# A change to a kernel

A Trainium2 kernel in raw Bass. Each change is traced through the code before it is run; then its result is given, and at the end why.

## The inputs

From the reference program:

~~~python
kernel_name = 'mk_dlrm_tower_d1_rec_r8_fd3d3f'
~~~

The reference program's inputs, by name, type and shape:

~~~text
dense_ctx: float32 [2048, 16]
ids: int32 [2048, 32]
tbl_0: float32 [1000, 64]
tbl_1: float32 [1000, 64]
tbl_2: float32 [1250, 64]
tbl_3: float32 [12500, 64]
tbl_4: float32 [1250, 64]
tbl_5: float32 [125000, 64]
tbl_6: float32 [125000, 64]
tbl_7: float32 [12500, 64]
tbl_8: float32 [12500, 64]
tbl_9: float32 [1250, 64]
tbl_10: float32 [1000, 64]
tbl_11: float32 [1250, 64]
tbl_12: float32 [1250, 64]
tbl_13: float32 [1250, 64]
tbl_14: float32 [12500, 64]
tbl_15: float32 [125000, 64]
tbl_16: float32 [1250, 64]
tbl_17: float32 [1250, 64]
tbl_18: float32 [1250, 64]
tbl_19: float32 [1000, 64]
tbl_20: float32 [1000, 64]
tbl_21: float32 [12500, 64]
tbl_22: float32 [12500, 64]
tbl_23: float32 [1000, 64]
tbl_24: float32 [12500, 64]
tbl_25: float32 [1000, 64]
tbl_26: float32 [1250, 64]
tbl_27: float32 [1250, 64]
tbl_28: float32 [1250, 64]
tbl_29: float32 [1250, 64]
tbl_30: float32 [1250, 64]
tbl_31: float32 [1250, 64]
W_top1: float32 [512, 512]
b_top1: float32 [512]
W_top2: float32 [512, 256]
b_top2: float32 [256]
W_top3: float32 [256, 1]
L0_rec_kernel: float32 [64, 496, 64]
~~~

## The kernel

This version passes the check below.

~~~python
from contextlib import ExitStack
import concourse.bass as bass
from concourse import mybir
F32 = mybir.dt.float32
F32R = mybir.dt.float32r
I32 = mybir.dt.int32
ALU = mybir.AluOpType
ACT = mybir.ActivationFunctionType
P = 128
BATCH, FIELDS, E = 2048, 32, 64
PAIRS = FIELDS * (FIELDS - 1) // 2
DENSE, H1, H2 = 16, 512, 256
CHUNK = 512
CHUNKS = BATCH // CHUNK
SUBS = CHUNK // P
GROUPS = FIELDS // 2
ROW_SLOTS = 4
SPLIT_SLOTS = 4
PROD_SLOTS = 4
STAGE_SLOTS = 3
STAGE_UNITS = 2
AHEAD = 5
DOUBLED_AHEAD = 2
EARLY_FIELDS = 11
KT = H1 // P
OT = H1 // P
HT = H2 // P
SEL_ROWS = 32
LAST_ROWS = SEL_ROWS - DENSE // 4
def plan_units():
    units = []
    for g in range(1, GROUPS):
        if g % 2:
            units.append(("diag", g // 2))
        units += [("full", a, g) for a in range(g)]
    return units
UNITS = plan_units()
NU = len(UNITS)
STAGES = NU // STAGE_UNITS
UNIT_AT = {u: n for n, u in enumerate(UNITS)}
def sum_plan():
    return [(n, x) for n, u in enumerate(UNITS) for x in range(1 if u[0] == "diag" else 2)]
SUMS = sum_plan()
PER_TILE = 4 * SEL_ROWS // 2
def pairs_of(n, x):
    u = UNITS[n]
    if u[0] == "diag":
        return [(4 * u[1], 4 * u[1] + 1), (4 * u[1] + 2, 4 * u[1] + 3)]
    return [(2 * u[1], 2 * u[2] + x), (2 * u[1] + 1, 2 * u[2] + x)]
def last_unit_of(f):
    if f % FIELDS == 0:
        return -1
    return UNIT_AT[("diag", f // 4)] if f % 4 == 1 else UNIT_AT[("full", f // 2 - 1, f // 2)]
def plan_events():
    events, f = [], AHEAD
    for n in range(NU):
        events.append(("unit", n))
        due = last_unit_of(f - SPLIT_SLOTS) + (1 if f > EARLY_FIELDS else 0)
        if f < FIELDS + AHEAD and due <= n and not late_pair(f, n):
            events.append(("prep", f))
            f += 1
    return events + [("prep", f) for f in range(f, FIELDS + AHEAD)]
def late_pair(f, n):
    return f >= FIELDS and n <= UNIT_AT[("full", (f - FIELDS) // 2, GROUPS - 1)] + 1
EVENTS = plan_events()
def plan_sums_at():
    at, issued = [], 0
    for kind, n in EVENTS:
        ready = sum(s[0] <= n - 2 for s in SUMS) if kind == "unit" else 0
        todo = []
        while ready - issued >= 4:
            todo += range(issued, issued + 4)
            issued += 4
        if kind == "unit" and issued < sum(s[0] <= n - PROD_SLOTS + 1 for s in SUMS):
            todo += range(issued, ready)
            issued = ready
        at.append(todo)
    return at, list(range(issued, len(SUMS)))
SUMS_AT, SUMS_LEFT = plan_sums_at()
def stage_target(n):
    return min(STAGES, 6 + 2 * n)
FIRST_STAGES = 6
STAGE_COLS = STAGE_UNITS * 2 * P
GROUP_OF = [2 * u[1] + 1 if u[0] == "diag" else u[2] for u in UNITS]
Z_LOADS = 5
MLP_LOADS = 2 + 4 + (CHUNKS - 1) * Z_LOADS
def tower_kernel(nc, ids, dense_t, k_units, w1, b1, w2, b2, w3, tables, y_out):
    ctx = ExitStack()
    with ctx:
        def sb(name, shape, dt=F32):
            return ctx.enter_context(nc.sbuf_tensor(name, shape, dt))
        def ps(name, shape):
            return ctx.enter_context(nc.psum_tensor(name, shape, F32))
        def sem(name):
            return ctx.enter_context(nc.semaphore(name))
        kw_at = -(-nc.sbuf_base // 32) * 32
        kw = sb("kw", [P, NU * 2 * P], F32R)
        x_pair = sb("x_pair", [P, GROUPS - 1, CHUNK])
        x_diag = sb("x_diag", [P, CHUNK])
        x_high = sb("x_high", [P, SPLIT_SLOTS, CHUNK], F32R)
        x_low = sb("x_low", [P, SPLIT_SLOTS, CHUNK], F32R)
        prod = sb("prod", [P, PROD_SLOTS, 2, CHUNK])
        rows = sb("rows", [P, ROW_SLOTS, SUBS, 2, E])
        k_raw_at = -(-nc.sbuf_base // 32) * 32
        k_raw = sb("k_raw", [P, STAGE_SLOTS, STAGE_UNITS * 2 * P])
        idx = sb("idx", [P, 2, FIELDS // 2 * SUBS], I32)
        ident = sb("ident", [P, P])
        sel = sb("sel", [P, 2 * SEL_ROWS])
        b1_sb = sb("b1_sb", [P, OT])
        b2_sb = sb("b2_sb", [P, HT])
        w3_sb = sb("w3_sb", [P, HT])
        z_out = nc.alloc_sbuf_tensor_at("z_out", [P, CHUNK], F32, offset=k_raw_at)
        taken = [kw_at]
        def over_kw(name, shape):
            t = nc.alloc_sbuf_tensor_at(name, shape, F32, offset=taken[0])
            n = 4
            for d in shape[1:]:
                n *= d
            taken[0] += n
            return t
        z_in = over_kw("z_in", [P, CHUNKS, KT, CHUNK])
        w1_sb = over_kw("w1_sb", [P, KT, H1])
        w2_sb = over_kw("w2_sb", [P, OT, H2])
        units_under_loads = -(-(taken[0] - kw_at) // (2 * P * 4))
        h1_sb = over_kw("h1_sb", [P, OT, CHUNK])
        h2_sb = over_kw("h2_sb", [P, HT, CHUNK])
        y_sb = over_kw("y_sb", [1, BATCH])
        assert taken[0] - kw_at <= NU * 2 * P * 4
        z_dram = nc.dram_tensor("z_scratch", [CHUNKS, KT, P, CHUNK], F32, kind="Internal").ap()
        t_ps = [ps(f"t_ps{i}", [P, 2, CHUNK]) for i in range(2)]
        z_ps = [ps(f"z_ps{i}", [P, CHUNK]) for i in range(2)]
        xt_ps = [ps(f"xt_ps{i}", [P, CHUNK]) for i in range(2)]
        idx_landed = [sem(f"idx_landed{i}") for i in range(2)]
        rows_landed = [sem(f"rows_landed{i}") for i in range(ROW_SLOTS)]
        k_landed = [sem(f"k_landed{i}") for i in range(STAGE_SLOTS)]
        small_landed = sem("small_landed")
        zeros_set = sem("zeros_set")
        ident_set = sem("ident_set")
        sel_zeros_set = sem("sel_zeros_set")
        sel_set = sem("sel_set")
        field_turn = sem("field_turn")
        rows_doubled = sem("rows_doubled")
        xt_ready = sem("xt_ready")
        x_copied = sem("x_copied")
        x_ready = sem("x_ready")
        k_high = sem("k_high")
        k_ready = sem("k_ready")
        t_ready = sem("t_ready")
        prod_ready = sem("prod_ready")
        prod_used = sem("prod_used")
        z_copied = sem("z_copied")
        z_stored = sem("z_stored")
        mlp_landed = sem("mlp_landed")
        z_last_landed = sem("z_last_landed")
        h1_summed = sem("h1_summed")
        h1_ready = sem("h1_ready")
        h2_summed = sem("h2_summed")
        h2_ready = sem("h2_ready")
        y_summed = sem("y_summed")
        y_ready = sem("y_ready")
        y_stored = sem("y_stored")
        block = ctx.enter_context(nc.Block())
        @block.sync
        def _(sp):
            def load_idx(c, half):
                sp.dma_start(idx[:, half, :], ids[c, half]).then_inc(idx_landed[half], 16)
            for half in range(2):
                load_idx(0, half)
            for s in range(STAGES):
                slot = s % STAGE_SLOTS
                if s >= STAGE_SLOTS:
                    sp.wait_ge(k_ready, s - STAGE_SLOTS + 1)
                src = k_units[:, s * STAGE_UNITS * 2 * P:(s + 1) * STAGE_UNITS * 2 * P]
                for half in range(2):
                    sp.dma_start(k_raw[64 * half:64 * half + 64, slot, :], src).then_inc(k_landed[slot], 16)
                if s == 4:
                    sp.dma_start(b1_sb[:, :], b1).then_inc(small_landed, 16)
                    sp.dma_start(b2_sb[:, :], b2).then_inc(small_landed, 16)
                    sp.dma_start(w3_sb[:, :], w3).then_inc(small_landed, 16)
            def store_z(c, k):
                sp.wait_ge(z_copied, c * KT + k + 1)
                sp.dma_start(z_dram[c, k], z_out[:, :]).then_inc(z_stored, 16)
            def next_idx(c, half):
                sp.wait_ge(rows_doubled, c * FIELDS + (half + 1) * (FIELDS // 2))
                load_idx(c + 1, half)
            def load_z(c, landed):
                sp.dma_start(z_in[:, c, 0:KT - 1, :], z_dram[c, 0:KT - 1].rearrange("k p b -> p k b")
                             ).then_inc(landed, 16)
                for q in range(4):
                    own = slice(SEL_ROWS * q, SEL_ROWS * q + LAST_ROWS)
                    sp.dma_start(z_in[own, c, KT - 1, :], z_dram[c, KT - 1, own, :]).then_inc(landed, 16)
            with sp.Fori(0, CHUNKS - 1) as c:
                store_z(c, 0)
                next_idx(c, 0)
                store_z(c, 1)
                store_z(c, 2)
                next_idx(c, 1)
                store_z(c, 3)
            store_z(CHUNKS - 1, 0)
            next_idx(CHUNKS - 1, 0)
            store_z(CHUNKS - 1, 1)
            sp.wait_ge(t_ready, (CHUNKS - 1) * NU + units_under_loads)
            sp.wait_ge(z_stored, (CHUNKS - 1) * KT * 16)
            sp.dma_start(w1_sb[:, :, :], w1).then_inc(mlp_landed, 16)
            sp.dma_start(w2_sb[:, :, :], w2).then_inc(mlp_landed, 16)
            for q in range(4):
                sp.dma_start(z_in[SEL_ROWS * q + LAST_ROWS:SEL_ROWS * (q + 1), :, KT - 1, :],
                             dense_t[q * (DENSE // 4):(q + 1) * (DENSE // 4), :].rearrange("d (c b) -> d c b", c=CHUNKS)
                             ).then_inc(mlp_landed, 16)
            for c in range(CHUNKS - 1):
                load_z(c, mlp_landed)
            store_z(CHUNKS - 1, 2)
            store_z(CHUNKS - 1, 3)
            sp.wait_ge(z_stored, CHUNKS * KT * 16)
            load_z(CHUNKS - 1, z_last_landed)
            sp.wait_ge(y_ready, CHUNKS)
            sp.dma_start(y_out, y_sb[:, :]).then_inc(y_stored, 16)
            sp.wait_ge(y_stored, 16)
        @block.gpsimd
        def _(pool):
            nc.gpsimd.memset(ident[:, :], 0.0).then_inc(zeros_set, 1)
            pool.wait_ge(zeros_set, 1)
            nc.gpsimd.affine_select(out=ident[:, :], in_=ident[:, :], compare_op=ALU.not_equal, fill=1.0,
                                    base=0, pattern=[[-1, P]], channel_multiplier=1).then_inc(ident_set, 1)
            def gather(c, f, first):
                half, at = f // (FIELDS // 2), f % (FIELDS // 2)
                if at == 0:
                    pool.wait_ge(idx_landed[half], c * 16 + 16)
                if not first or f >= ROW_SLOTS:
                    pool.wait_ge(xt_ready, c * FIELDS + f - ROW_SLOTS + 1)
                pool.sem_inc(field_turn, 1)
                for t in range(SUBS):
                    nc.gpsimd.indirect_dma_start(
                        out=rows[:, f % ROW_SLOTS, t, 0, :], out_offset=None, in_=tables[f],
                        in_offset=bass.IndirectOffsetOnAxis(ap=idx[:, half, at * SUBS + t:at * SUBS + t + 1], axis=0),
                    ).then_inc(rows_landed[f % ROW_SLOTS], 16)
            for f in range(FIELDS):
                gather(0, f, True)
            with pool.Fori(1, CHUNKS) as c:
                for f in range(FIELDS):
                    gather(c, f, False)
            for f in range(AHEAD + DOUBLED_AHEAD):
                gather(CHUNKS, f, False)
        @block.scalar
        def _(act):
            def double_rows(c, f):
                gathers = (c * (FIELDS // ROW_SLOTS) + f // ROW_SLOTS + 1) * SUBS
                act.wait_ge(rows_landed[f % ROW_SLOTS], gathers * 16)
                nc.scalar.activation(rows[:, f % ROW_SLOTS, :, 1, :], rows[:, f % ROW_SLOTS, :, 0, :],
                                     ACT.Copy).then_inc(rows_doubled, 1)
            def split_high(s):
                act.wait_ge(k_landed[s % STAGE_SLOTS], 32 * (s // STAGE_SLOTS + 1))
                nc.scalar.activation(kw[:, s * STAGE_COLS:(s + 1) * STAGE_COLS], k_raw[:, s % STAGE_SLOTS, :],
                                     ACT.Copy).then_inc(k_high, 1)
            def copy_field(c, f):
                act.wait_ge(xt_ready, c * FIELDS + f + 1)
                xt, g = xt_ps[f % 2], f % FIELDS // 2
                if f % 4 == 2:
                    if f >= AHEAD:
                        act.wait_ge(prod_ready, c * NU + UNIT_AT[("diag", f // 4 - 1)] + 1)
                    act.wait_ge(x_copied, c * FIELDS + f - 1)
                    nc.scalar.activation(x_diag[0:64, :], x_pair[0:64, g - 1, :], ACT.Copy)
                    nc.scalar.activation(x_diag[64:128, :], xt[64:128, :], ACT.Copy)
                side = slice(64, 128) if f % 2 else slice(0, 64)
                if f >= FIELDS:
                    act.wait_ge(prod_ready, c * NU + UNIT_AT[("full", g, GROUPS - 1)] + 1)
                if f % FIELDS == 0:
                    nc.scalar.activation(x_pair[side, g, :], xt[side, :], ACT.Copy).then_inc(x_copied, 1)
                    return
                if g < GROUPS - 1:
                    nc.scalar.activation(x_pair[side, g, :], xt[side, :], ACT.Copy)
                if f >= AHEAD and (f - SPLIT_SLOTS) % FIELDS:
                    act.wait_ge(t_ready, c * NU + last_unit_of(f - SPLIT_SLOTS) + 1)
                nc.scalar.activation(x_high[:, f % SPLIT_SLOTS, :], xt[:, :], ACT.Copy).then_inc(x_copied, 1)
            def copy_z(c, k, first):
                last_sum = min((k + 1) * PER_TILE, len(SUMS)) - 1
                act.wait_ge(prod_used, c * NU + SUMS[last_sum][0] + 1)
                if first and k == 0:
                    act.wait_ge(k_ready, STAGES)
                if not first or k >= 1:
                    act.wait_ge(z_stored, (c * KT + k) * 16)
                nc.scalar.activation(z_out[:, :], z_ps[k % 2][:, :], ACT.Copy).then_inc(z_copied, 1)
            def chunk(c, first):
                staged, issued, copied = FIRST_STAGES, 0, 0
                for todo, (kind, n) in zip(SUMS_AT, EVENTS):
                    if kind == "unit":
                        while first and staged < stage_target(n):
                            split_high(staged)
                            staged += 1
                    else:
                        copy_field(c, n)
                        double_rows(c, n + DOUBLED_AHEAD)
                    if copied < (issued - 1) // PER_TILE:
                        copy_z(c, copied, first)
                        copied += 1
                    issued += len(todo)
                for k in range(copied, KT):
                    copy_z(c, k, first)
            for f in range(DOUBLED_AHEAD):
                double_rows(0, f)
            for s in range(FIRST_STAGES):
                split_high(s)
            for f in range(AHEAD):
                copy_field(0, f)
                double_rows(0, f + DOUBLED_AHEAD)
            chunk(0, True)
            with act.Fori(1, CHUNKS) as c:
                chunk(c, False)
            def relu_1(n, first):
                for o in range(OT):
                    act.wait_ge(h1_summed, n * OT + o + 1)
                    if not first and o == 0:
                        act.wait_ge(h2_summed, n * HT)
                    nc.scalar.activation(h1_sb[:, o, :], t_ps[o // 2][:, o % 2, :], ACT.Relu,
                                         bias=b1_sb[:, o:o + 1]).then_inc(h1_ready, 1)
            def relu_2(n, first):
                for o in range(HT):
                    act.wait_ge(h2_summed, n * HT + o + 1)
                    if not first and o == 0:
                        act.wait_ge(y_summed, n)
                    nc.scalar.activation(h2_sb[:, o, :], z_ps[o][:, :], ACT.Relu,
                                         bias=b2_sb[:, o:o + 1]).then_inc(h2_ready, 1)
            act.wait_ge(small_landed, 48)
            relu_1(0, True)
            relu_2(0, True)
            with act.Fori(1, CHUNKS - 1) as n:
                relu_1(n, False)
                relu_2(n, False)
            relu_1(CHUNKS - 1, False)
            relu_2(CHUNKS - 1, False)
        @block.vector
        def _(dve):
            def split_low(s):
                cols = slice(s * STAGE_COLS, (s + 1) * STAGE_COLS)
                dve.wait_ge(k_high, s + 1)
                nc.vector.tensor_tensor(kw[64:128, cols], k_raw[64:128, s % STAGE_SLOTS, :],
                                        kw[64:128, cols].bitcast(F32), ALU.subtract).then_inc(k_ready, 1)
            def low_part(c, f):
                dve.wait_ge(x_copied, c * FIELDS + f + 1)
                if f % FIELDS == 0:
                    dve.sem_inc(x_ready, 1)
                    return
                slot = f % SPLIT_SLOTS
                nc.vector.tensor_tensor(x_low[:, slot, :], xt_ps[f % 2][:, :], x_high[:, slot, :].bitcast(F32),
                                        ALU.subtract).then_inc(x_ready, 1)
            def multiply(c, n, first):
                dve.wait_ge(t_ready, c * NU + n + 1)
                if not first or n >= PROD_SLOTS:
                    dve.wait_ge(prod_used, c * NU + n - PROD_SLOTS + 1)
                if UNITS[n][0] == "diag":
                    nc.vector.tensor_tensor(prod[:, n % PROD_SLOTS, 0, :], t_ps[n % 2][:, 0, :], x_diag[:, :],
                                            ALU.mult).then_inc(prod_ready, 1)
                else:
                    x_i = x_pair[:, UNITS[n][1]:UNITS[n][1] + 1, :].to_broadcast([P, 2, CHUNK])
                    nc.vector.tensor_tensor(prod[:, n % PROD_SLOTS, :, :], t_ps[n % 2][:, :, :], x_i,
                                            ALU.mult).then_inc(prod_ready, 1)
            def chunk(c, first):
                staged = FIRST_STAGES
                for kind, n in EVENTS:
                    if kind == "unit":
                        while first and staged < stage_target(n):
                            split_low(staged)
                            staged += 1
                        multiply(c, n, first)
                    else:
                        low_part(c, n)
            nc.vector.memset(sel[:, :], 0.0).then_inc(sel_zeros_set, 1)
            dve.wait_ge(sel_zeros_set, 1)
            nc.vector.memset(sel[0:64, SEL_ROWS - 2:SEL_ROWS - 1], 1.0).then_inc(sel_set, 1)
            nc.vector.memset(sel[64:128, SEL_ROWS - 1:SEL_ROWS], 1.0).then_inc(sel_set, 1)
            for s in range(FIRST_STAGES):
                split_low(s)
            for f in range(AHEAD):
                low_part(0, f)
            chunk(0, True)
            with dve.Fori(1, CHUNKS) as c:
                chunk(c, False)
            with dve.Fori(0, CHUNKS) as n:
                dve.wait_ge(y_summed, n + 1)
                nc.vector.tensor_copy(y_sb[0:1, bass.ds(n * CHUNK, CHUNK)], xt_ps[0][0:1, :]).then_inc(y_ready, 1)
        @block.tensor
        def _(pe):
            def transpose(c, f, first):
                pe.wait_ge(rows_doubled, c * FIELDS + f + 1)
                if not first or f >= 2:
                    pe.wait_ge(x_ready, c * FIELDS + f - 1)
                for t in range(SUBS):
                    last = nc.tensor.transpose(xt_ps[f % 2][:, t * P:(t + 1) * P],
                                               rows[:, f % ROW_SLOTS, t, :, :].rearrange("p a e -> p (a e)"),
                                               ident[:, :])
                last.then_inc(xt_ready, 1)
            def contract(c, n, first):
                u = UNITS[n]
                if not first or n >= 2:
                    pe.wait_ge(prod_ready, c * NU + n - 1)
                if n == 0 or GROUP_OF[n] != GROUP_OF[n - 1]:
                    pe.wait_ge(x_ready, c * FIELDS + 2 * GROUP_OF[n] + 2)
                if first and n % STAGE_UNITS == 0:
                    pe.wait_ge(k_ready, n // STAGE_UNITS + 1)
                for x in range(2):
                    k_part = kw[:, (2 * n + x) * P:(2 * n + x + 1) * P]
                    diag = u[0] == "diag"
                    out = t_ps[n % 2][:, 0 if diag else x, :]
                    slot = (4 * u[1] + 1 + 2 * x if diag else 2 * u[2] + x) % SPLIT_SLOTS
                    nc.tensor.matmul(out, k_part, x_high[:, slot, :], start=not (diag and x), stop=False)
                    last = nc.tensor.matmul(out, k_part, x_low[:, slot, :], start=False, stop=not (diag and not x))
                last.then_inc(t_ready, 1)
            def sum_over_e(c, m, first):
                n, x = SUMS[m]
                k, q, r = m // PER_TILE, m % 4, m % PER_TILE // 4
                if m % PER_TILE == 0 and not (first and k < 2):
                    pe.wait_ge(z_copied, c * KT + k - 1)
                if x == 0:
                    pe.wait_ge(prod_ready, c * NU + n + 1)
                mm = nc.tensor.matmul(z_ps[k % 2][SEL_ROWS * q:SEL_ROWS * (q + 1), :],
                                      sel[:, SEL_ROWS - 2 - 2 * r:2 * SEL_ROWS - 2 - 2 * r], prod[:, n % PROD_SLOTS, x, :],
                                      start=r == 0, stop=m + 4 >= len(SUMS) or r == PER_TILE // 4 - 1)
                if m == len(SUMS) - 1 or SUMS[m + 1][0] != n:
                    mm.then_inc(prod_used, 1)
            def chunk(c, first):
                for todo, (kind, n) in zip(SUMS_AT, EVENTS):
                    if kind == "unit":
                        contract(c, n, first)
                    else:
                        transpose(c, n, first)
                    for m in todo:
                        sum_over_e(c, m, first)
                for m in SUMS_LEFT:
                    sum_over_e(c, m, first)
            pe.wait_ge(ident_set, 1)
            pe.wait_ge(sel_set, 2)
            for f in range(AHEAD):
                transpose(0, f, True)
            chunk(0, True)
            with pe.Fori(1, CHUNKS) as c:
                chunk(c, False)
            def layer_1(n, first):
                for o in range(OT):
                    if not first:
                        pe.wait_ge(h1_ready, (n - 1) * OT + o + 1)
                    for k in range(KT):
                        last = nc.tensor.matmul(t_ps[o // 2][:, o % 2, :], w1_sb[:, k, o * P:(o + 1) * P],
                                                z_in[:, n, k, :], start=k == 0, stop=k == KT - 1)
                    last.then_inc(h1_summed, 1)
            def layer_2(n, first):
                pe.wait_ge(h1_ready, (n + 1) * OT)
                for o in range(HT):
                    if not first:
                        pe.wait_ge(h2_ready, (n - 1) * HT + o + 1)
                    for k in range(OT):
                        last = nc.tensor.matmul(z_ps[o][:, :], w2_sb[:, k, o * P:(o + 1) * P], h1_sb[:, k, :],
                                                start=k == 0, stop=k == OT - 1)
                    last.then_inc(h2_summed, 1)
            def layer_3(n, first):
                pe.wait_ge(h2_ready, (n + 1) * HT)
                if not first:
                    pe.wait_ge(y_ready, n)
                for k in range(HT):
                    last = nc.tensor.matmul(xt_ps[0][0:1, :], w3_sb[:, k:k + 1], h2_sb[:, k, :],
                                            start=k == 0, stop=k == HT - 1)
                last.then_inc(y_summed, 1)
            pe.wait_ge(mlp_landed, 16 * MLP_LOADS)
            pe.wait_ge(z_copied, CHUNKS * KT)
            pe.wait_ge(x_ready, CHUNKS * FIELDS + AHEAD)
            pe.wait_ge(small_landed, 48)
            layer_1(0, True)
            layer_1(1, False)
            layer_2(0, True)
            layer_3(0, True)
            with pe.Fori(2, CHUNKS - 1) as n:
                layer_1(n, False)
                layer_2(n - 1, False)
                layer_3(n - 1, False)
            pe.wait_ge(z_last_landed, 16 * Z_LOADS)
            layer_1(CHUNKS - 1, False)
            for n in range(CHUNKS - 2, CHUNKS):
                layer_2(n, False)
                layer_3(n, False)
def kernel(**inputs):
    import numpy as np
    import concourse.bacc as bacc
    from concourse.bass_utils import run_bass_kernel_spmd
    ids = np.asarray(inputs["ids"])
    by_chunk = ids.reshape(CHUNKS, SUBS, P, 2, FIELDS // 2).transpose(0, 3, 2, 4, 1)
    by_chunk = by_chunk.reshape(CHUNKS, 2, P, FIELDS // 2 * SUBS)
    by_chunk = np.concatenate([by_chunk, by_chunk[:1]], axis=0)
    pair_at = {}
    for n, (i, j) in enumerate(zip(*np.triu_indices(FIELDS, k=1))):
        pair_at[int(i), int(j)] = n
    k = np.asarray(inputs["L0_rec_kernel"])
    k_units = np.zeros((E, NU, 2, 2, E), k.dtype)
    for n, u in enumerate(UNITS):
        if u[0] == "diag":
            for x, pair in enumerate(pairs_of(n, 0)):
                k_units[:, n, x, x] = k[:, pair_at[pair]]
        else:
            for x in range(2):
                for y, pair in enumerate(pairs_of(n, x)):
                    k_units[:, n, x, y] = k[:, pair_at[pair]]
    w1 = np.asarray(inputs["W_top1"])
    order = np.zeros((KT, 4, SEL_ROWS), np.int64)
    for m, (n, x) in enumerate(SUMS):
        for y, pair in enumerate(pairs_of(n, x)):
            order[m // PER_TILE, m % 4, 2 * (m % PER_TILE // 4) + y] = pair_at[pair]
    order[KT - 1, :, LAST_ROWS:] = PAIRS + np.arange(DENSE).reshape(4, DENSE // 4)
    def tiles(a, n):
        return np.ascontiguousarray(a.reshape(n, P, -1).transpose(1, 0, 2))
    arrays = {
        "ids": by_chunk,
        "dense_t": np.asarray(inputs["dense_ctx"]).T,
        "k_units": k_units.reshape(E, NU * 2 * P),
        "w1": tiles(w1[order.reshape(-1)], KT),
        "b1": np.asarray(inputs["b_top1"]).reshape(OT, P).T,
        "w2": tiles(np.asarray(inputs["W_top2"]), OT),
        "b2": np.asarray(inputs["b_top2"]).reshape(HT, P).T,
        "w3": np.asarray(inputs["W_top3"]).reshape(HT, P).T,
    }
    arrays |= {f"tbl_{f}": np.asarray(inputs[f"tbl_{f}"]) for f in range(FIELDS)}
    arrays = {name: np.ascontiguousarray(a) for name, a in arrays.items()}
    nc = bacc.Bacc("TRN2", target_bir_lowering=False, num_devices=1)
    ap = {name: nc.dram_tensor(f"{name}_dram", a.shape, mybir.dt.from_np(a.dtype), kind="ExternalInput").ap()
          for name, a in arrays.items()}
    y = nc.dram_tensor("y_dram", (1, BATCH), F32, kind="ExternalOutput").ap()
    tower_kernel(nc, ap["ids"], ap["dense_t"], ap["k_units"], ap["w1"], ap["b1"], ap["w2"], ap["b2"], ap["w3"],
                 [ap[f"tbl_{f}"] for f in range(FIELDS)], y)
    r = run_bass_kernel_spmd(nc, [{f"{name}_dram": a for name, a in arrays.items()}], core_ids=[0])
    return r.results[0]["y_dram"].reshape(BATCH, 1)
~~~

## The check

Each version is built for the chip and then run in the instruction-level simulator with its race detector on. The run must end, and the outputs must be finite and agree with the reference within bounds. A version can fail by a data race, a semaphore race, a deadlock, NaN or inf, wrong values, a read of memory that it has not written, or a refusal by the build. The simulator fills memory that was never written with NaN and refuses most reads of bytes that still belong to an earlier tile.

## Change 1, to the kernel above

~~~diff
--- before.py
+++ after.py
@@ -14,14 +14,16 @@
 CHUNKS = BATCH // CHUNK
 SUBS = CHUNK // P
 GROUPS = FIELDS // 2
-ROW_SLOTS = 4
+ROW_SLOTS = 8
+TWICE_SLOTS = 2
 SPLIT_SLOTS = 4
 PROD_SLOTS = 4
-STAGE_SLOTS = 3
-STAGE_UNITS = 2
+STAGE_SLOTS = 2
 AHEAD = 5
 DOUBLED_AHEAD = 2
-EARLY_FIELDS = 11
+EARLY_FIELDS = 10
+DELAY = 2
+FIRST_STAGES = 6
 KT = H1 // P
 OT = H1 // P
 HT = H2 // P
@@ -36,8 +38,13 @@
     return units
 UNITS = plan_units()
 NU = len(UNITS)
-STAGES = NU // STAGE_UNITS
+UNIT_COLS = [3 * E if u[0] == "diag" else 4 * E for u in UNITS]
+COL_OF = [sum(UNIT_COLS[:n]) for n in range(NU)]
+KW_COLS = sum(UNIT_COLS)
+STAGE_COLS = 8 * E
+STAGES = -(-KW_COLS // STAGE_COLS)
 UNIT_AT = {u: n for n, u in enumerate(UNITS)}
+GROUP_OF = [2 * u[1] + 1 if u[0] == "diag" else u[2] for u in UNITS]
 def sum_plan():
     return [(n, x) for n, u in enumerate(UNITS) for x in range(1 if u[0] == "diag" else 2)]
 SUMS = sum_plan()
@@ -52,17 +59,35 @@
         return -1
     return UNIT_AT[("diag", f // 4)] if f % 4 == 1 else UNIT_AT[("full", f // 2 - 1, f // 2)]
 def plan_events():
-    events, f = [], AHEAD
+    after = {}
+    for f in range(AHEAD, FIELDS + AHEAD):
+        free = last_unit_of(f - SPLIT_SLOTS)
+        g = f // 2 - 1
+        if f < EARLY_FIELDS:
+            at = free
+        elif f < FIELDS:
+            at = UNIT_AT[("full", 0, g)] + (1 if f % 2 == 0 else g // 2)
+        elif f < FIELDS + 2:
+            at = UNIT_AT[("full", 0, GROUPS - 1)] + (3 if f % 2 == 0 else 7)
+        else:
+            at = NU - 1
+        after.setdefault(at, []).append(f)
+    events = []
     for n in range(NU):
-        events.append(("unit", n))
-        due = last_unit_of(f - SPLIT_SLOTS) + (1 if f > EARLY_FIELDS else 0)
-        if f < FIELDS + AHEAD and due <= n and not late_pair(f, n):
-            events.append(("prep", f))
-            f += 1
-    return events + [("prep", f) for f in range(f, FIELDS + AHEAD)]
-def late_pair(f, n):
-    return f >= FIELDS and n <= UNIT_AT[("full", (f - FIELDS) // 2, GROUPS - 1)] + 1
+        events += [("unit", n)] + [("prep", f) for f in after.get(n, [])]
+    return events
 EVENTS = plan_events()
+def plan_vector_events():
+    events = [e for e in EVENTS if e[0] == "unit"]
+    for f in reversed(range(AHEAD, FIELDS + AHEAD)):
+        at = [e for e in EVENTS[:EVENTS.index(("prep", f))] if e[0] == "unit"][-1][1]
+        if f < FIELDS:
+            at = max(at, min(at + DELAY, GROUP_OF.index(f // 2) - 2))
+        elif f < FIELDS + 2:
+            at += DELAY
+        events.insert(events.index(("unit", at)) + 1, ("prep", f))
+    return events
+VECTOR_EVENTS = plan_vector_events()
 def plan_sums_at():
     at, issued = [], 0
     for kind, n in EVENTS:
@@ -77,11 +102,10 @@
         at.append(todo)
     return at, list(range(issued, len(SUMS)))
 SUMS_AT, SUMS_LEFT = plan_sums_at()
+def stages_of(n):
+    return -(-(COL_OF[n] + UNIT_COLS[n]) // STAGE_COLS)
 def stage_target(n):
-    return min(STAGES, 6 + 2 * n)
-FIRST_STAGES = 6
-STAGE_COLS = STAGE_UNITS * 2 * P
-GROUP_OF = [2 * u[1] + 1 if u[0] == "diag" else u[2] for u in UNITS]
+    return min(STAGES, FIRST_STAGES + 2 * n)
 Z_LOADS = 5
 MLP_LOADS = 2 + 4 + (CHUNKS - 1) * Z_LOADS
 def tower_kernel(nc, ids, dense_t, k_units, w1, b1, w2, b2, w3, tables, y_out):
@@ -94,15 +118,16 @@
         def sem(name):
             return ctx.enter_context(nc.semaphore(name))
         kw_at = -(-nc.sbuf_base // 32) * 32
-        kw = sb("kw", [P, NU * 2 * P], F32R)
+        kw = sb("kw", [P, KW_COLS], F32R)
         x_pair = sb("x_pair", [P, GROUPS - 1, CHUNK])
         x_diag = sb("x_diag", [P, CHUNK])
         x_high = sb("x_high", [P, SPLIT_SLOTS, CHUNK], F32R)
         x_low = sb("x_low", [P, SPLIT_SLOTS, CHUNK], F32R)
         prod = sb("prod", [P, PROD_SLOTS, 2, CHUNK])
-        rows = sb("rows", [P, ROW_SLOTS, SUBS, 2, E])
+        rows = sb("rows", [P, ROW_SLOTS, SUBS, E])
+        rows_twice = sb("rows_twice", [P, TWICE_SLOTS, SUBS, 2, E])
         k_raw_at = -(-nc.sbuf_base // 32) * 32
-        k_raw = sb("k_raw", [P, STAGE_SLOTS, STAGE_UNITS * 2 * P])
+        k_raw = sb("k_raw", [P, STAGE_SLOTS, STAGE_COLS])
         idx = sb("idx", [P, 2, FIELDS // 2 * SUBS], I32)
         ident = sb("ident", [P, P])
         sel = sb("sel", [P, 2 * SEL_ROWS])
@@ -121,11 +146,11 @@
         z_in = over_kw("z_in", [P, CHUNKS, KT, CHUNK])
         w1_sb = over_kw("w1_sb", [P, KT, H1])
         w2_sb = over_kw("w2_sb", [P, OT, H2])
-        units_under_loads = -(-(taken[0] - kw_at) // (2 * P * 4))
+        units_under_loads = sum(4 * col < taken[0] - kw_at for col in COL_OF)
         h1_sb = over_kw("h1_sb", [P, OT, CHUNK])
         h2_sb = over_kw("h2_sb", [P, HT, CHUNK])
         y_sb = over_kw("y_sb", [1, BATCH])
-        assert taken[0] - kw_at <= NU * 2 * P * 4
+        assert taken[0] - kw_at <= KW_COLS * 4
         z_dram = nc.dram_tensor("z_scratch", [CHUNKS, KT, P, CHUNK], F32, kind="Internal").ap()
         t_ps = [ps(f"t_ps{i}", [P, 2, CHUNK]) for i in range(2)]
         z_ps = [ps(f"z_ps{i}", [P, CHUNK]) for i in range(2)]
@@ -170,9 +195,9 @@
                 slot = s % STAGE_SLOTS
                 if s >= STAGE_SLOTS:
                     sp.wait_ge(k_ready, s - STAGE_SLOTS + 1)
-                src = k_units[:, s * STAGE_UNITS * 2 * P:(s + 1) * STAGE_UNITS * 2 * P]
+                lo, hi = s * STAGE_COLS, min((s + 1) * STAGE_COLS, KW_COLS)
                 for half in range(2):
-                    sp.dma_start(k_raw[64 * half:64 * half + 64, slot, :], src).then_inc(k_landed[slot], 16)
+                    sp.dma_start(k_raw[64 * half:64 * half + 64, slot, 0:hi - lo], k_units[:, lo:hi]).then_inc(k_landed[slot], 16)
                 if s == 4:
                     sp.dma_start(b1_sb[:, :], b1).then_inc(small_landed, 16)
                     sp.dma_start(b2_sb[:, :], b2).then_inc(small_landed, 16)
@@ -227,11 +252,11 @@
                 if at == 0:
                     pool.wait_ge(idx_landed[half], c * 16 + 16)
                 if not first or f >= ROW_SLOTS:
-                    pool.wait_ge(xt_ready, c * FIELDS + f - ROW_SLOTS + 1)
+                    pool.wait_ge(rows_doubled, c * FIELDS + f - ROW_SLOTS + 1)
                 pool.sem_inc(field_turn, 1)
                 for t in range(SUBS):
                     nc.gpsimd.indirect_dma_start(
-                        out=rows[:, f % ROW_SLOTS, t, 0, :], out_offset=None, in_=tables[f],
+                        out=rows[:, f % ROW_SLOTS, t, :], out_offset=None, in_=tables[f],
                         in_offset=bass.IndirectOffsetOnAxis(ap=idx[:, half, at * SUBS + t:at * SUBS + t + 1], axis=0),
                     ).then_inc(rows_landed[f % ROW_SLOTS], 16)
             for f in range(FIELDS):
@@ -246,12 +271,13 @@
             def double_rows(c, f):
                 gathers = (c * (FIELDS // ROW_SLOTS) + f // ROW_SLOTS + 1) * SUBS
                 act.wait_ge(rows_landed[f % ROW_SLOTS], gathers * 16)
-                nc.scalar.activation(rows[:, f % ROW_SLOTS, :, 1, :], rows[:, f % ROW_SLOTS, :, 0, :],
+                nc.scalar.activation(rows_twice[:, f % TWICE_SLOTS, :, :, :],
+                                     rows[:, f % ROW_SLOTS, :, None, :].to_broadcast([P, SUBS, 2, E]),
                                      ACT.Copy).then_inc(rows_doubled, 1)
             def split_high(s):
                 act.wait_ge(k_landed[s % STAGE_SLOTS], 32 * (s // STAGE_SLOTS + 1))
-                nc.scalar.activation(kw[:, s * STAGE_COLS:(s + 1) * STAGE_COLS], k_raw[:, s % STAGE_SLOTS, :],
-                                     ACT.Copy).then_inc(k_high, 1)
+                lo, hi = s * STAGE_COLS, min((s + 1) * STAGE_COLS, KW_COLS)
+                nc.scalar.activation(kw[:, lo:hi], k_raw[:, s % STAGE_SLOTS, 0:hi - lo], ACT.Copy).then_inc(k_high, 1)
             def copy_field(c, f):
                 act.wait_ge(xt_ready, c * FIELDS + f + 1)
                 xt, g = xt_ps[f % 2], f % FIELDS // 2
@@ -331,10 +357,10 @@
         @block.vector
         def _(dve):
             def split_low(s):
-                cols = slice(s * STAGE_COLS, (s + 1) * STAGE_COLS)
+                lo, hi = s * STAGE_COLS, min((s + 1) * STAGE_COLS, KW_COLS)
                 dve.wait_ge(k_high, s + 1)
-                nc.vector.tensor_tensor(kw[64:128, cols], k_raw[64:128, s % STAGE_SLOTS, :],
-                                        kw[64:128, cols].bitcast(F32), ALU.subtract).then_inc(k_ready, 1)
+                nc.vector.tensor_tensor(kw[64:128, lo:hi], k_raw[64:128, s % STAGE_SLOTS, 0:hi - lo],
+                                        kw[64:128, lo:hi].bitcast(F32), ALU.subtract).then_inc(k_ready, 1)
             def low_part(c, f):
                 dve.wait_ge(x_copied, c * FIELDS + f + 1)
                 if f % FIELDS == 0:
@@ -356,7 +382,7 @@
                                             ALU.mult).then_inc(prod_ready, 1)
             def chunk(c, first):
                 staged = FIRST_STAGES
-                for kind, n in EVENTS:
+                for kind, n in VECTOR_EVENTS:
                     if kind == "unit":
                         while first and staged < stage_target(n):
                             split_low(staged)
@@ -386,7 +412,7 @@
                     pe.wait_ge(x_ready, c * FIELDS + f - 1)
                 for t in range(SUBS):
                     last = nc.tensor.transpose(xt_ps[f % 2][:, t * P:(t + 1) * P],
-                                               rows[:, f % ROW_SLOTS, t, :, :].rearrange("p a e -> p (a e)"),
+                                               rows_twice[:, f % TWICE_SLOTS, t, :, :].rearrange("p a e -> p (a e)"),
                                                ident[:, :])
                 last.then_inc(xt_ready, 1)
             def contract(c, n, first):
@@ -395,11 +421,12 @@
                     pe.wait_ge(prod_ready, c * NU + n - 1)
                 if n == 0 or GROUP_OF[n] != GROUP_OF[n - 1]:
                     pe.wait_ge(x_ready, c * FIELDS + 2 * GROUP_OF[n] + 2)
-                if first and n % STAGE_UNITS == 0:
-                    pe.wait_ge(k_ready, n // STAGE_UNITS + 1)
+                if first:
+                    pe.wait_ge(k_ready, stages_of(n))
                 for x in range(2):
-                    k_part = kw[:, (2 * n + x) * P:(2 * n + x + 1) * P]
                     diag = u[0] == "diag"
+                    at = COL_OF[n] + (E if diag else P) * x
+                    k_part = kw[:, at:at + P]
                     out = t_ps[n % 2][:, 0 if diag else x, :]
                     slot = (4 * u[1] + 1 + 2 * x if diag else 2 * u[2] + x) % SPLIT_SLOTS
                     nc.tensor.matmul(out, k_part, x_high[:, slot, :], start=not (diag and x), stop=False)
@@ -488,15 +515,13 @@
     for n, (i, j) in enumerate(zip(*np.triu_indices(FIELDS, k=1))):
         pair_at[int(i), int(j)] = n
     k = np.asarray(inputs["L0_rec_kernel"])
-    k_units = np.zeros((E, NU, 2, 2, E), k.dtype)
+    parts, zeros = [], np.zeros((E, E), k.dtype)
     for n, u in enumerate(UNITS):
         if u[0] == "diag":
-            for x, pair in enumerate(pairs_of(n, 0)):
-                k_units[:, n, x, x] = k[:, pair_at[pair]]
+            first, second = (k[:, pair_at[pair]] for pair in pairs_of(n, 0))
+            parts += [first, zeros, second]
         else:
-            for x in range(2):
-                for y, pair in enumerate(pairs_of(n, x)):
-                    k_units[:, n, x, y] = k[:, pair_at[pair]]
+            parts += [k[:, pair_at[pair]] for x in range(2) for pair in pairs_of(n, x)]
     w1 = np.asarray(inputs["W_top1"])
     order = np.zeros((KT, 4, SEL_ROWS), np.int64)
     for m, (n, x) in enumerate(SUMS):
@@ -508,7 +533,7 @@
     arrays = {
         "ids": by_chunk,
         "dense_t": np.asarray(inputs["dense_ctx"]).T,
-        "k_units": k_units.reshape(E, NU * 2 * P),
+        "k_units": np.concatenate(parts, axis=1),
         "w1": tiles(w1[order.reshape(-1)], KT),
         "b1": np.asarray(inputs["b_top1"]).reshape(OT, P).T,
         "w2": tiles(np.asarray(inputs["W_top2"]), OT),
~~~

### Trace

1. Hunks in order.
- Constants: `ROW_SLOTS` 4→8, new `TWICE_SLOTS = 2`, `STAGE_SLOTS` 3→2, `EARLY_FIELDS` 10, `DELAY` 2.
- Packed columns: `UNIT_COLS`, `COL_OF`, `KW_COLS`, `STAGES`; a diag unit shrinks from 256 columns to 192.
- `plan_events` gets explicit prep positions; new `VECTOR_EVENTS` moves only the vector engine's preps.
- `stages_of`; `stage_target` unchanged in value.
- Buffers: `kw`, `rows`, new `rows_twice`, `k_raw`; `units_under_loads` and the assert.
- Sync stage loads; the gather waits on `rows_doubled` instead of `xt_ready`; `double_rows` writes `rows_twice` from a broadcast; `split_high`/`split_low` use `lo:hi`.
- The transpose reads `rows_twice`; `contract` waits on `k_ready` every unit and uses a new `k_part`.
- Host: `k_units` is a concatenation.

2. Numbers. NU is 8 diag + 120 full = 128. `KW_COLS` = 8·192 + 120·256 = 32256, and 32256/512 = 63 stages exactly, so no ragged stage. Bytes per partition: `kw` −2048, `rows` 8·4·64·4 = 8192 as before, `rows_twice` +4096, `k_raw` 6144→4096, −2048. The net is zero, so space is unchanged. `z_out` takes 2048 bytes, the first slot of `k_raw`. The overlays total 45056 + 8192 + 4096 + 8192 = 65536, below 129024.

3. Are the diag weights still right? Host parts are `[first, zeros, second]`. `at = COL_OF[n] + E * x`: x=0 reads [first|0], x=1 reads [0|second], the former block layout. The last read column is 64+128 = 192, the unit's own end. Full units append x outer, y inner, at offset 128x+64y, matching `P * x`. Values agree.

4. Stage pipeline with two slots. Load s waits `k_ready` ≥ s−1, so `split_low(s-2)` has finished reading the slot; `split_high(s-2)` precedes it through `k_high`. `k_landed[slot]` gets 32 per stage, and the wait is 32·(s//2+1). The next increments start only after that stage is consumed, so the count is unambiguous. Can it jam? At unit n the scalar engine splits stages 6+2(n−1) and the next, needing `split_low` up to 6+2n−3, which the vector engine issues before `multiply(n-1)`. That requires only `multiply(n-2)` and low parts placed after units ≤ n−2, whose copies the scalar engine has already passed. No cycle there. All 63 stages are split by n=29; `copy_z` k=0 waits `k_ready` 63 and comes after more than 64 sums, around unit 35.

5. `contract` waits `stages_of(n)`: n=0 gives 1; n=127 gives 63. The target 6+2n stays above it, so every column is written before it is read.

6. Rows. Gather f waits `rows_doubled` ≥ 32c+f−7, so `double_rows(f-8)`, the slot's only reader now, is complete. The landed wait is (4c+f//8+1)·64; f=38 uses slot 6 and gives 4(c+1)+1 groups, correct. The trailing loop gathers 7 fields, 0..6, and the largest doubled is 36+2 = 38, meaning 6. Index reload waits 16 and 32 doubles, implying those gathers landed.

7. Who protects `rows_twice`? `double_rows(f+2)` writes the slot `transpose(f)` reads. It always follows `copy_field(c, f)`, whose `act.wait_ge(xt_ready, c * FIELDS + f + 1)` is on the last transpose. TensorE matmuls complete in program order, as the Trainium skill's TensorE page states, so all four reads are done. Prologue doubles 0 and 1 fill both slots first; parity survives 32 fields per chunk. The transpose waits `rows_doubled` f+1. The broadcast source is [128,4,2,64] with a zero step, a read by ScalarE from SBUF at fp32; both shapes agree. Whether a handle accepts `None` in its index is not printed.

8. Prep positions. Units: g1 at 0, g2 at 2, g3 at 4, g4 at 8, g5 at 12, g6 at 18, g14 at 98, g15 at 112. Tensor positions: f5→0, 6→1, 7→1, 8→3, 9→4, 10→8, 11→10, 12→13, 13→15, 30→98, 31→105, 32→116, 33→120, 34..36→127. Slot freedom `last_unit_of(f-4)`: f10 needs 7, f12 needs 11, f13 needs 12, f28 needs 83 against 85, f33 needs 112, f34 needs 127. Each is at or before its position, so the `t_ready` wait is always reachable.

9. Vector positions: f5→0, 6→2, 7→2, 8→5, 9→6, 10→10, 11→10, 12→15, 13→16, 32→118, 33→122, 34..36→127. Reverse insertion keeps order. Could the delay deadlock? `transpose(f)` needs `low_part(f-2)`: f7 after unit 1 needs f5 after 0; f8 after 3 needs f6 after 2; f10 after 8 needs f8 after 5; f12 after 13 needs f10 after 10; f34 after 127 needs f32 after 118. Always an earlier unit, so the vector engine gets there first. Group starts: contract 4 needs f7 after 2; contract 8 needs f9 after 6; contract 12 needs f11 after 10; also reachable.

10. Hazards under the delay. `x_pair[g]` and `x_diag` are read by multiplies of later units than the `low_part` that waited `x_copied`. `x_high` slot f%4 is rewritten after `xt_ready` f, which implies `low_part(f-2)` and hence f−4 finished. f=36 skips its `t_ready` wait, but its transpose follows contract 127. For f≥32, `prod_ready` waits are on units 112, 113, 114, 115; these precede the transposes on TensorE and resolve.

11. The sequencer-only `dve.sem_inc(x_ready, 1)` at f=32 could pass an unfinished `low_part(31)`. It sits after `multiply(118)`, which waits on contracts of group 15, which waited `x_ready` 32. Ordered.

12. Sums. `multiply(n)` needs units ≤ n−4 summed; the flush at event n−1 covers them, and those sums need only earlier products. `copy_z` follows the recomputed `SUMS_AT` shared by both engines. z tile 2 waits copy 0, placed many units earlier. Closed.

13. Overlay. w1 waits `t_ready` 384 plus the count of units whose `4 * col` lies below 45056. Columns grow with n, so every overlapped reader is counted, a straddling unit included.

14. Weighing: no fault surfaced. The riskiest new access is the two-slot `rows_twice` write, closed by the `xt_ready` wait in `copy_field`; next is the vector delay, closed by the position lists. Residual doubt lies with the `None` broadcast in the build and an unlisted mid-range position. The forecast is that the version should pass.

Verdict before the run: it passes the check (chance of passing: 86 in 100).

### Result

The version passed the check.

## Why change 1 passed

A near version deadlocked:

~~~text
DeadlockException: Deadlock detected!
simulate(): machine quiescent with 18 timeline(s) still parked — deadlock:
  core 0 I-1656: parked on SemWait { wait: SyncWait { sync_type: semaphore, id: 123, ant_name: Some("k_ready"), wait_mode: sem_ge_imm, wait_value: Some(63), wait_reg: None }, receive_overhead_ns: 8 }
  core 0 I-201: parked on SemWait { wait: SyncWait { sync_type: semaphore, id: 123, ant_name: Some("k_ready"), wait_mode: sem_ge_imm, wait_value: Some(45), wait_reg: None }, receive_overhead_ns: 0 }
[cut]
~~~

From that version to this one:

~~~diff
--- before.py
+++ after.py
@@ -106,5 +106,5 @@
     return -(-(COL_OF[n] + UNIT_COLS[n]) // STAGE_COLS)
 def stage_target(n):
-    return min(STAGES, FIRST_STAGES + n)
+    return min(STAGES, FIRST_STAGES + 2 * n)
 Z_LOADS = 5
 MLP_LOADS = 2 + 4 + (CHUNKS - 1) * Z_LOADS
~~~

The easiest place to break is the scalar engine's own queue in the first chunk. `copy_z(0, 0)` holds `act.wait_ge(k_ready, STAGES)`, and STAGES is 63. The splits that let `k_ready` rise are issued on that same queue by `while first and staged < stage_target(n):`. All 63 must therefore stand before that copy.

The sum plan puts the 65th sum in the batch at unit 37, which brings `issued` to 68, so the copy falls in the event of unit 38. With `FIRST_STAGES + 2 * n` the target is capped at 63 from unit 29 on, nine units early.

With `FIRST_STAGES + n` only 6 + 38 = 44 stages are split by then, and 63 would come at unit 57. The scalar engine parks with stage 44 still behind it. The message fits: I-1656 waits for `k_ready` 63, likely this copy. I-201 waits for 45, likely the sync engine before loading stage 46, since `k_ready` stopped at 44. The message names no engine.

The deciding rule comes from the code: an in-order queue must not wait for a count that can be reached only through its own later instructions. The parent kernel has the same wait, with 64 stages and `6 + 2 * n`. The `rows_twice` reuse is held by `act.wait_ge(xt_ready, c * FIELDS + f + 1)`.

On a chip. No chip run of this version is shown, and a pass in the simulator leaves that open.

The trace in hindsight. The forecast was right. Step 4 decided it: it set "All 63 stages are split by n=29" against the wait for 63 in `copy_z`. One number there is false: the copy comes not "around unit 35" but at unit 38. `issued` is 64 after unit 35 and 68 after unit 37, and the scalar loop tests it before adding the current batch. The real margin is nine units.

Step 7 left the `None` index as a guess about the builder; the result settles that it builds and gives right values. The doubt about mid-range prep positions, traced only at samples in steps 8 and 9, is settled for the simulator. Some of those samples are false. By `(1 if f % 2 == 0 else g // 2)` the preps of fields 10, 12, 28 and 30 follow units 9, 14, 86 and 99, not 8, 13, 85 and 98, and the vector engine's prep of field 12 follows unit 16, not 15. Each is one unit later than traced, and the slot and ordering conclusions still hold. The "Always an earlier unit" of step 9 also misses field 36: it needs field 34, whose prep follows unit 127 as well, but `multiply(127)` needs only contracts and sums that TensorE issues before that transpose. Step 1 calls `stage_target` unchanged in value, but its cap falls from 64 to 63.

To carry over. When staged loading is repacked or its pace changed, find the first unit at which an engine waits for the full stage count, and check that the same engine's queue has issued every split before it.
